# A change to a kernel

A Trainium2 kernel in raw Bass. Each change is traced through the code before it is run; then its result is given, and at the end why.

## The inputs

The reference program's inputs, by name, type and shape:

~~~text
x: float32 [16, 128, 128]
ctx_1024: float32 [16, 128, 128]
L0_attn_Wq: float32 [128, 128]
L0_attn_bq: float32 [128]
L0_attn_Wk: float32 [128, 128]
L0_attn_bk: float32 [128]
L0_attn_Wv: float32 [128, 128]
L0_attn_bv: float32 [128]
L0_attn_Wo: float32 [128, 128]
L0_attn_bo: float32 [128]
L0_attn_rel_k: float32 [41, 8]
L0_attn_rel_v: float32 [41, 8]
L0_xattn_Wq: float32 [128, 128]
L0_xattn_bq: float32 [128]
L0_xattn_Wk: float32 [128, 128]
L0_xattn_bk: float32 [128]
L0_xattn_Wv: float32 [128, 128]
L0_xattn_bv: float32 [128]
L0_xattn_Wo: float32 [128, 128]
L0_xattn_bo: float32 [128]
L0_ffn_router_w: float32 [128, 8]
L0_ffn_router_b: float32 [8]
L0_ffn_sw1: float32 [128, 256]
L0_ffn_sb1: float32 [256]
L0_ffn_sw2: float32 [256, 128]
L0_ffn_sb2: float32 [128]
L0_ffn_rw1: float32 [8, 128, 256]
L0_ffn_rb1: float32 [8, 256]
L0_ffn_rw2: float32 [8, 256, 128]
L0_ffn_rb2: float32 [8, 128]
~~~

## The kernel

This version passes the check below. Parts that the changes do not touch are left out, as marked.

~~~python
import concourse.bass as bass
from concourse import mybir
from contextlib import ExitStack
F32 = mybir.dt.float32
BF16 = mybir.dt.bfloat16
ACT = mybir.ActivationFunctionType
ALU = mybir.AluOpType
AXIS = mybir.AxisListType
P = 128
S = 128
E = 128
H = 16
HD = E // H
MAX_REL = 20
NREL = 2 * MAX_REL + 1
NB = 4
T = NB * S
HB = H * NB
HB_TILE = 8
TILE = HB_TILE * S
NT = HB // HB_TILE
BANK = 512
NQ = 4
QD = P // NQ
HQ = H // NQ
NEXP = 8
TOP_K = 2
HID = 256
NF = HID // P
NPC = 3
WIN = 2 * S - 1
WPAD = 256
EPS = 1e-5
TWO_ONES = 1.0019378662109375
SCALE = float(HD) ** -0.5
MASKED = -1.0e30
Q_PART = [0, 1, 2, 0, 1, 0]
K_PART = [0, 1, 0, 1, 0, 2]
NC = len(Q_PART)
KZ = 65
NSH = 3
KD2 = KZ + NSH
def runs(parts):
    out = []
    for c, p in enumerate(parts):
        if out and out[-1][1] + out[-1][2] == p and out[-1][0] + out[-1][2] == c:
            out[-1][2] += 1
        else:
            out.append([c, p, 1])
    return out
SCHEDULE = """
0load 1load 0xT 0q 0v 0k 0cT 0loadc 0st_q 0st_k 1xT 0ck 1q 0bias.0 0cv 0bias.1 0bias.2 0bias.3 0bias.4 0bias.5
0bias.6 0bias.7 0p1.0 0p1.1 0p1.2 0p1.3 0p1.4 0p1.5 0m.0 0p1.6 0p1.7 0p2.0 0m.1 0p2.1 0p2.2 0p2.3 0pv.0 0p2.4
0p2.5 0pv.1 0p2.6 0p2.7 0pvT.0 0pvT.1 0pv.2 1st_q 1k 0w2.0 0w2.1 0w2.2 0pv.3 0w2.3 0pvT.2 0pvT.3 0w2T.0 0w2T.1
0w2T.2 0w2T.3 1bias.0 1loadc 1bias.1 0X 0XT 1bias.2 1bias.3 0o 1bias.4 1bias.5 1v 0ln 0st_ck 1st_k 1bias.6
1bias.7 1p1.0 0x1T 0cq 1p1.1 1p1.2 0st_cq 1cT 1p1.3 1p1.4 2load 1m.0 0c1.0 0c1.1 0c1.2 0c1.3 1p2.0 1p2.1 0c1.4
2xT 0cm.0 1pv.0 1p2.2 0c1.5 1p2.3 0c1.6 0c1.7 0c2.0 0cm.1 0c2.1 1p1.5 0c2.2 1pvT.0 1p1.6 0cpv.0 0c2.3 1pv.1
1p1.7 0cpvT.0 0c2.4 0cpv.1 0c2.5 1m.1 0c2.6 2q 2st_q 0c2.7 0cpv.2 1pvT.1 0cpvT.1 1p2.4 1p2.5 0cpvT.2 0cpv.3
1p2.6 1p2.7 1cv 2loadc 0cpvT.3 0cX 1pv.2 1ck 1w2.0 0cXT 2k 1w2.1 1pv.3 1w2.2 0co 0cln 1pvT.2 1w2.3 1pvT.3
2bias.0 1w2T.0 2bias.1 1w2T.1 1w2T.2 1w2T.3 1X 0x2T 2v 0r 1XT 2bias.2 2bias.3 1o 2bias.4 2bias.5 2st_k 0g
2bias.6 1ln 2bias.7 0up.0 2p1.0 0up.1 1x1T 2p1.1 0up.2 0up.3 1st_ck 3load 1cq 0up.4 0dn.0 2p1.2 0up.5 2p1.3
0up.6 0dn.1 0up.7 2p1.4 0up.8 1st_cq 0dn.2 0up.9 0up.10 2m.0 1c1.0 0up.11 1c1.1 0dn.3 1c1.2 2p2.0 0dn.4 2cT
2p2.1 0up.12 1c1.3 0up.13 1c1.4 1cm.0 1c1.5 2ck 1c1.6 0up.14 0dn.5 1c2.0 0dn.6 1c2.1 0up.15 1c1.7 0up.16 2p1.5
0up.17 3loadc 1cm.1 1c2.2 2pv.0 1cpv.0 2p1.6 1c2.3 3xT 2p1.7 2pvT.0 1c2.4 3q 1c2.5 1cpv.1 2m.1 1c2.6 0dn.7
1cpvT.0 1c2.7 1cpv.2 2p2.2 1cpvT.1 2p2.3 1cpvT.2 2p2.4 1cpv.3 2p2.5 2cv 2p2.6 2p2.7 0dn.8 1cpvT.3 2pv.1 3st_q
2pv.2 2w2.0 2pvT.1 2pv.3 1cX 1cXT 0fln 2w2.1 1co 1cln 2w2.2 2pvT.2 2w2.3 2pvT.3 3v 2w2T.0 3k 2w2T.1 3bias.0
2w2T.2 1x2T 2w2T.3 3bias.1 2X 3bias.2 1r 2XT 2st_ck 1up.0 3bias.3 2o 3bias.4 1up.1 3bias.5 2ln 1g 3st_k 3bias.6
3bias.7 3p1.0 2x1T 1up.2 2cq 2st_cq 1up.3 1up.4 1up.5 3p1.1 1dn.0 3p1.2 1dn.1 3p1.3 1dn.2 1up.6 1up.7 1up.8
2c1.0 2c1.1 2c1.2 2c1.3 1up.9 3p1.4 2cm.0 2c1.4 1up.10 2c1.5 1dn.3 3cT 1up.11 2c1.6 2c2.0 1dn.4 2c1.7 2c2.1 3ck
1dn.5 2c2.2 2cpv.0 2c2.3 2cm.1 1up.12 3p1.5 1up.13 3p1.6 2cpvT.0 1up.14 1up.15 2cpv.1 2c2.4 3m.0 1dn.6 2c2.5
2c2.6 3p1.7 2cpvT.1 2c2.7 2cpv.2 3p2.0 3p2.1 3m.1 2cpvT.2 2cpv.3 3p2.2 1dn.7 2cX 2cpvT.3 3st_ck 1up.16 1up.17
3p2.3 3cv 2cXT 3p2.4 3pv.0 3p2.5 3p2.6 3pv.1 3p2.7 2co 1dn.8 3pvT.0 3pv.2 3w2.0 3pvT.1 3w2.1 2x2T 2cln 3pv.3
3w2.2 1fln 2r 3w2.3 3pvT.2 3pvT.3 3w2T.0 3w2T.1 3w2T.2 2up.0 3w2T.3 3X 2up.1 2up.2 2g 3XT 2up.3 3o 3ln 2up.4
2dn.0 2up.5 2dn.1 3x1T 2up.6 3cq 2up.7 2up.8 2dn.2 2dn.3 2up.9 2up.10 3st_cq 2up.11 2dn.4 2up.12 2dn.5 2up.13
3c1.0 3c1.1 2up.14 3c1.2 3c1.3 2up.15 3c1.4 3cm.0 2up.16 3c1.5 3c1.6 2dn.6 2up.17 3c2.0 3c1.7 2dn.7 3c2.1 3cm.1
3c2.2 3c2.3 3cpv.0 2dn.8 3c2.4 3c2.5 3cpv.1 3c2.6 3c2.7 3cpv.2 3cpvT.0 2fln 3cX 3cpvT.1 3cpv.3 3cpvT.2 3cpvT.3
# ... lines 77 to 79 left out
def steps(text):
    out = []
    for word in text.split():
        name, _, t = word[1:].partition(".")
        out.append((int(word[0]), name, int(t or 0)))
    return out
F_STEPS = {"xT", "q", "k", "v", "m", "pv", "w2", "pvT", "w2T", "XT", "o", "cT", "ck", "cv", "x1T", "cq", "cm",
           "cpv", "cpvT", "cXT", "co", "x2T", "r", "g", "up", "dn"}
S_STEPS = {"bias", "p1", "p2", "c1", "c2"}
def build(nc, x, ctx, sw, cw, rel_k, rel_v, router_w, router_b, sw1, sb1, sw2, sb2,
          rw1, rb1, rw2, rb2, rel_ext, spread, out):
    NCH = x.shape[0] // NB
# ... lines 92 to 94 left out
    ORDER = steps(SCHEDULE)
    WEIGHTS_AT = next(s for s in ORDER if s[1] in ("ck", "cv", "bias"))
    F_USES = [s for s in ORDER if s[1] in F_STEPS]
    S_USES = [s for s in ORDER if s[1] in S_STEPS]
    F_USE = {s: n for n, s in enumerate(F_USES)}
    S_USE = {s: n for n, s in enumerate(S_USES)}
    TR_READERS = {"xT": ("q", "k", "v"), "cT": ("ck", "cv"), "x1T": ("cq",), "XT": ("o",), "cXT": ("co",)}
    TR_USES = [s for s in ORDER if s[1] in TR_READERS]
    TR_LAST = {u: [s for s in ORDER if s[0] == u[0] and s[1] in TR_READERS[u[1]]][-1] for u in TR_USES}
    OT_USES = [s for s in ORDER if s[1] in ("pv", "cpv")]
    st = ExitStack()
    with st:
        def sb(name, shape, dt=F32):
            return st.enter_context(nc.sbuf_tensor(name, shape, dt))
        def sem(name):
            return st.enter_context(nc.semaphore(name))
# ... lines 111 to 116 left out
        rb_row = sb("rb_row", [P, NEXP])
        hb = sb("hb", [P, NEXP + 1, NF])
        ob = sb("ob", [NEXP + 1, E])
        w1 = sb("w1", [P, NEXP + 1, HID])
        w2 = sb("w2", [P, NEXP + 1, NF, E])
        wr = sb("wr", [P, NEXP])
        tri = sb("tri", [P, NEXP, NEXP])
        epst = sb("epst", [P, NB])
        halfm = sb("halfm", [P, NB])
        RK = sb("RK", [KZ, WPAD], BF16)
        RV = sb("RV", [P, S, HD])
        xin = [sb(f"xin{i}", [P, NB, E]) for i in range(2)]
        cin = sb("cin", [P, NB, E])
        TR = [sb(f"TR{i}", [P, T]) for i in range(2)]
        x2T = sb("x2T", [P, T])
        part = [sb(f"part{i}", [P, 3, T], BF16) for i in range(3)]
        rest = [sb(f"rest{i}", [P, T]) for i in range(2)]
        QS = [sb(f"QS{i}", [KD2, HB * S], BF16) for i in range(2)]
        KS = [sb(f"KS{i}", [KD2, HB * S], BF16) for i in range(2)]
        VA = [sb(f"VA{i}", [P, NB, H, HD + 1]) for i in range(2)]
        ST = sb("ST", [P, HB * S])
        onesr = sb("onesr", [KD2, P], BF16)
        PC = sb("PC", [P, NPC, TILE])
        MX = [sb(f"MX{i}", [P, HB * NQ]) for i in range(2)]
        NM = [sb(f"NM{i}", [P, 2, QD]) for i in range(2)]
        NR = [sb(f"NR{i}", [P, 2, QD]) for i in range(2)]
        MP = [sb(f"MP{i}", [P, NSH, 2, QD], BF16) for i in range(2)]
        OT = sb("OT", [P, 2 * BANK])
        OW = sb("OW", [P, H * S])
        X = [sb(f"X{i}", [P, NB, H, HD + 1]) for i in range(2)]
        Y = sb("Y", [P, NB, E])
# ... lines 148 to 160 left out
        HT = [sb(f"HT{i}", [P, NF, T]) for i in range(2)]
        wnat = OT[:, 0:8 * P].rearrange("p (w i) -> p w i", w=8)
        relx = OW[0:HD, 0:WPAD]
        relr = OW[0:HD, WPAD:2 * WPAD]
        relp = OW[0:HD, 2 * WPAD:2 * WPAD + 3 * WPAD // 2].bitcast(BF16).rearrange("d (p w) -> d p w", p=3)
        brows = OW[0:NQ, 4 * WPAD:4 * WPAD + E]
        cmp_, cmp2 = (rest[i][:, 0:NB * NEXP * NEXP].rearrange("p (b e j) -> p b e j", e=NEXP, j=NEXP) for i in range(2))
        rank = sb("rank", [P, NB, NEXP])
        ps_s = [st.enter_context(nc.psum_tensor(f"ps_s{i}", [P, TILE], F32)) for i in range(2)]
        ps_f = [st.enter_context(nc.psum_tensor(f"ps_f{i}", [P, BANK], F32)) for i in range(4)]
# ... lines 171 to 173 left out
        ld_e = sem("ld_e")
        ld_rel = sem("ld_rel")
        ext_done = sem("ext_done")
        ld_rk = sem("ld_rk")
        ld_rv = sem("ld_rv")
        ld_x = sem("ld_x")
        ld_c = sem("ld_c")
        c_pool = sem("c_pool")
        zeroed = [sem(f"zeroed{i}") for i in range(2)]
        ones = sem("ones")
        shift_ones = sem("shift_ones")
        rk_zero = sem("rk_zero")
        c_dve = sem("c_dve")
        rel_step = sem("rel_step")
        wt_ps = sem("wt_ps")
        wt_sb = sem("wt_sb")
        spread_out = {k: sem(f"spread_out_{k}") for k in ("q", "k", "ck", "cq")}
        s_full = sem("s_full")
        f_full = sem("f_full")
        T_ready = {k: sem(f"{k}_ready") for k in ("xT", "x1T", "x2T", "cT", "XT", "cXT")}
        hi_ready = {k: sem(f"hi_{k}") for k in ("q", "k", "ck", "cq")}
        rest_ready = {k: sem(f"rest_{k}") for k in ("q", "k", "ck", "cq")}
        mid_ready = {k: sem(f"mid_{k}") for k in ("q", "k", "ck", "cq")}
        low_ready = {k: sem(f"low_{k}") for k in ("q", "k", "ck", "cq")}
        stacked = {k: sem(f"stacked_{k}") for k in ("q", "k", "ck", "cq")}
        va_ready = [sem(f"va_ready{i}") for i in range(2)]
        bias_ready = sem("bias_ready")
# ... lines 201 to 229 left out
        AB = {"q": 0, "k": 0, "ck": 1, "cq": 1}
        def released(s):
            ch, what, t = s
            return {
# ... lines 234 to 246 left out
                "dn": lambda: (dn_done, (NEXP + 1) * ch + t + 1),
                "bias": lambda: (bias_ready, NT * ch + t + 1), "p1": lambda: (sum_ready, NT * ch + t + 1),
                "p2": lambda: (sc_ready, NT * ch + t + 1), "c1": lambda: (mx_ready[1], NT * ch + t + 1),
                "c2": lambda: (ex_ready, NT * ch + t + 1), "up": lambda: (ht_ready, N_UP * ch + t + 1),
            }[what]()
        R_STEPS = 9
        N_UP = (NEXP + 1) * NF
        def take_f(pe, s):
            n = F_USE[s]
            if n == 3:
                pe.wait_ge(c_dve, 6)
            if n >= 4:
                pe.wait_ge(*released(F_USES[n - 4]))
            return ps_f[n % 4]
        def take_s(pe, s):
            n = S_USE[s]
            if n >= 2:
                pe.wait_ge(*released(S_USES[n - 2]))
            return ps_s[n % 2]
        def done_f(e, s):
            e.wait_ge(f_full, F_USE[s] + 1)
            return ps_f[F_USE[s] % 4]
        def transposed(s):
            return TR[TR_USES.index(s) % 2]
        def ot_slot(s):
            return OT_USES.index(s) % 2 * BANK
        def done_s(e, s):
            e.wait_ge(s_full, S_USE[s] + 1)
            return ps_s[S_USE[s] % 2]
        block = st.enter_context(nc.Block())
        N_E = 10
        q_runs, k_runs = runs(Q_PART), runs(K_PART)
        N_RUNS = {"q": len(q_runs), "k": len(k_runs), "ck": len(k_runs), "cq": len(q_runs)}
        SLOT = {"q": 0, "k": 1, "ck": 2, "cq": 3}
        @block.sync
        def _(sp):
            def load_x(ch):
                if ch >= 2:
                    sp.wait_ge(y_ready[0], ch - 1)
                for b in range(NB):
                    sp.dma_start(xin[ch % 2][b * QD:(b + 1) * QD, :, :], xv[ch, b]).then_inc(ld_x, 16)
            def load_c(ch):
                if ch:
                    done_f(sp, (ch - 1, "cT", 0))
                sp.dma_start(cin[:, :, :], cv[ch]).then_inc(ld_c, 16)
# ... lines 292 to 294 left out
            sp.dma_start(relx[:, S - 1 - MAX_REL:S + MAX_REL], rel_k.rearrange("r d -> d r"),
                         allow_slow_non_contiguous=True).then_inc(ld_rel, 16)
            for i, (w, _) in enumerate(cw):
                sp.dma_start(wnat[:, 4 + i, :], w).then_inc(ld_w[1], 16)
            for i, b in enumerate([sw[2][1], sw[3][1], cw[2][1], cw[3][1]]):
                sp.dma_start(brow[:, i, :], b.rearrange("(o e) -> o e", o=1).broadcast_to([P, E])).then_inc(ld_br, 16)
            load_c(0)
            sp.wait_ge(rel_step, 5)
            sp.wait_ge(rk_zero, 1)
            for c in range(NC):
                sp.dma_start(RK[c * HD:(c + 1) * HD, :], relp[:, K_PART[c], :]).then_inc(ld_rk, 16)
            def load_relative_values():
                n_end = S - 1 - MAX_REL
                sp.dma_start(rel_ext[n_end:S + MAX_REL, :], rel_v).then_inc(ext_done, 16)
                sp.dma_start(rel_ext[0:n_end, :], rel_v[0:1, :].broadcast_to([n_end, HD])).then_inc(ext_done, 16)
                sp.dma_start(rel_ext[S + MAX_REL:WIN, :],
                             rel_v[NREL - 1:NREL, :].broadcast_to([n_end, HD])).then_inc(ext_done, 16)
                sp.wait_ge(ext_done, 48)
                win = bass.AP(rel_ext.tensor, 0, [[HD, P], [HD, S], [1, HD]])
                sp.dma_start(RV[:, :, :], win).then_inc(ld_rv, 16)
            def load_experts():
# ... lines 316 to 326 left out
                sp.dma_start(w2[:, NEXP, :, :], sw2.rearrange("(f p) d -> p f d", p=P)).then_inc(ld_e, 16)
                sp.dma_start(wr[:, :], router_w).then_inc(ld_e, 16)
            def spread_parts(ch, what):
                sp.wait_ge(low_ready[what], ch + 1)
                sp.dma_start(spread[4 * ch + SLOT[what]].rearrange("e p t -> p e t"),
                             part[min(SLOT[what], 2)][:, :, :]).then_inc(spread_out[what], 16)
            def stack(ch, what):
                a = AB[what]
                if ch == 0:
                    sp.wait_ge(zeroed[a], 2)
                sp.wait_ge(spread_out[what], 16 * (ch + 1))
                if ch:
                    done_s(sp, (ch - 1, "c2" if a else "p2", NT - 1))
                dst, rr = (QS[a], q_runs) if what in ("q", "cq") else (KS[a], k_runs)
                rows = spread[4 * ch + SLOT[what]].rearrange("e (d h) t -> (e d) (h t)", h=H)
                for c, p, n_ in rr:
                    sp.dma_start(dst[c * HD:(c + n_) * HD, :],
                                 rows[p * HD:(p + n_) * HD, :]).then_inc(stacked[what], 16)
            def shifts(ch, a, t):
                sp.wait_ge(mp_step[a], 4 * (2 * ch + t) + 4)
                for p in range(NSH):
                    dst = QS[a][KZ + p:KZ + p + 1, t * P * QD:(t + 1) * P * QD]
                    sp.dma_start(dst.rearrange("o (r i) -> o r i", i=QD), MP[a][:, p, t, :]).then_inc(shifted[a][t], 16)
            for ch, what, t in ORDER:
                if what == "load" and ch:
                    load_x(ch)
                elif what == "loadc" and ch:
                    load_c(ch)
                elif what in SLOT:
                    spread_parts(ch, what)
                elif what[0:3] == "st_":
                    stack(ch, what[3:])
                    if ch == 0 and what == "st_k":
                        load_relative_values()
                        load_experts()
                elif what in ("m", "cm"):
                    shifts(ch, int(what == "cm"), t)
                elif what == "fln":
                    sp.wait_ge(ln_ready[2], ch + 1)
                    for b in range(NB):
                        sp.dma_start(ov[ch, b], acc[b * QD:(b + 1) * QD, :, :]).then_inc(stored, 16)
            sp.wait_ge(stored, 16 * NB * NCH)
        @block.gpsimd
        def _(g):
            def zeros(a):
                nc.gpsimd.memset(QS[a][0:KD2, :].bitcast(F32), 0.0).then_inc(zeroed[a], 1)
                nc.gpsimd.memset(KS[a][0:KD2, :].bitcast(F32), 0.0).then_inc(zeroed[a], 1)
            nc.gpsimd.memset(ident[:, :], 0.0).then_inc(c_pool, 1)
            g.wait_ge(c_pool, 1)
            nc.gpsimd.affine_select(out=ident[:, :], in_=ident[:, :], compare_op=ALU.not_equal, fill=1.0,
                                    base=0, pattern=[[-1, P]], channel_multiplier=1).then_inc(c_pool, 1)
            nc.gpsimd.memset(RK[0:KZ, :], 0.0).then_inc(rk_zero, 1)
            zeros(0)
            nc.gpsimd.memset(onesr[:, :], 0.0).then_inc(shift_ones, 1)
            g.wait_ge(shift_ones, 1)
            nc.gpsimd.memset(onesr[64:KD2, :], 1.0).then_inc(shift_ones, 1)
            g.wait_ge(shift_ones, 2)
            nc.gpsimd.memset(tri[:, :, :], 1.0).then_inc(c_pool, 1)
            nc.gpsimd.memset(epst[:, :], EPS).then_inc(c_pool, 1)
            nc.gpsimd.memset(halfm[:, :], -0.5).then_inc(c_pool, 1)
            nc.gpsimd.memset(maskT[:, :, :], 0.0).then_inc(c_pool, 1)
            g.wait_ge(c_pool, 6)
            nc.gpsimd.affine_select(out=maskT[:, :, :], in_=maskT[:, :, :], compare_op=ALU.is_ge, fill=MASKED,
                                    base=0, pattern=[[0, 1], [1, S]], channel_multiplier=-1).then_inc(c_pool, 1)
            nc.gpsimd.affine_select(out=tri[:, :, :], in_=tri[:, :, :], compare_op=ALU.is_gt, fill=0.0,
                                    base=0, pattern=[[1, NEXP], [-1, NEXP]], channel_multiplier=0).then_inc(c_pool, 1)
            nc.gpsimd.tensor_copy(identb[:, :], ident[:, :]).then_inc(c_pool, 1)
            g.wait_ge(c_pool, 9)
            zeros(1)
            g.wait_ge(ld_br, 16 * 4)
            for ch, what, t in ORDER:
                if what in ("xT", "x1T"):
                    a = int(what == "x1T")
                    r = x1 if a else xin[ch % 2]
                    done_f(g, (ch, what, 0))
                    nc.gpsimd.tensor_tensor(r[:, :, :], r[:, :, :],
                                            brow[:, 2 * a + 1:2 * a + 2, :].broadcast_to([P, NB, E]),
                                            ALU.add).then_inc(res_ready[a], 1)
                elif what == "c2":
                    n = NT * ch + t
                    g.wait_ge(ex_ready, n + 1)
                    w = PC[:, n % NPC, :].rearrange("p (g q) -> p g q", q=S)
                    nc.gpsimd.affine_select(out=w, in_=w, compare_op=ALU.is_ge, fill=0.0, base=0,
                                            pattern=[[0, HB_TILE], [1, S]], channel_multiplier=-1).then_inc(pr_ready[1], 1)
                elif what in ("o", "co", "fln"):
                    k = ["o", "co", "fln"].index(what)
                    g.wait_ge(mv_ready[k], ch + 1)
                    nc.gpsimd.tensor_tensor(ve[k][:, :], mv[k][:, :, 1], epst[:, :], ALU.add).then_inc(ve_ready[k], 1)
                    g.wait_ge(ve_ready[k], ch + 1)
                    nc.gpsimd.tensor_tensor(rstd[k][:, :], ve[k][:, :], halfm[:, :], ALU.pow).then_inc(rstd_ready[k], 1)
        @block.tensor
        def _(pe):
            pe.wait_ge(c_pool, 2)
            def weights(a):
                pe.wait_ge(ld_w[a], 16 * 4)
                for i in range(4):
                    nc.tensor.transpose(ps_s[a][:, i * P:(i + 1) * P], wnat[:, 4 * a + i, :],
                                        ident[:, :]).then_inc(wt_ps, 1)
            weights(0)
            pe.wait_ge(ld_b, 16 * 4)
            nc.tensor.transpose(ps_f[3][:, 0:NQ], brows, ident[0:NQ, 0:NQ]).then_inc(wt_ps, 1)
            pe.wait_ge(c_dve, 5)
            def transposes(s, src):
                ps = take_f(pe, s)
                for b in range(NB):
                    last = nc.tensor.transpose(ps[:, b * S:(b + 1) * S], src(b), ident[:, :])
                last.then_inc(f_full, 1)
            def project(s, w, src):
                ps = take_f(pe, s)
                nc.tensor.matmul(ps[:, :], wT[:, w, :], src[:, :], start=True, stop=True).then_inc(f_full, 1)
            def rows(s, w, src):
                ps = take_f(pe, s)
                for b in range(NB):
                    last = nc.tensor.matmul(ps[:, b * E:(b + 1) * E], src[:, b * S:(b + 1) * S], wT[:, w, :],
                                            start=True, stop=True)
                last.then_inc(f_full, 1)
            def queries(a, kd, h, b):
                if a:
                    return QS[1][0:kd, (h * NB + b) * S:(h * NB + b + 1) * S]
                return QS[0][0:kd, h * NB * S:(h + 1) * NB * S].rearrange("k (q b) -> k q b", b=NB)[:, :, b]
            def scores(s, a, kd, masked):
                ps, t = take_s(pe, s), s[2]
                for half in range(2):
                    if masked:
                        nc.tensor.matmul(ps[:, half * BANK:(half + 1) * BANK], identb[:, :],
                                         maskT[:, :, :].broadcast_to([P, 4, S]), start=True, stop=False,
                                         skip_group_check=True)
                    for j in range(NB):
                        h = 2 * t + half
                        c = (h * NB + j) * S
                        o = (half * NB + j) * S
                        last = nc.tensor.matmul(ps[:, o:o + S], KS[a][0:kd, c:c + S], queries(a, kd, h, j),
                                                start=not masked and j == 0, stop=j == NB - 1, skip_group_check=True)
                last.then_inc(s_full, 1)
            def shift_rows(s):
                ps, t = take_s(pe, s), s[2]
                for half in range(2):
                    c = t * TILE + half * BANK
                    last = nc.tensor.matmul(ps[:, half * BANK:(half + 1) * BANK], onesr[:, :], QS[0][0:KD2, c:c + BANK],
                                            start=True, stop=True)
                last.then_inc(s_full, 1)
            def maxima(s, a):
                ch, _, t = s
                pe.wait_ge(mx_ready[a], NT * ch + NT // 2 * (t + 1))
                ps = take_f(pe, s)
                nc.tensor.transpose(ps[:, 0:P], MX[a][:, t * P:(t + 1) * P], ident[:, :]).then_inc(f_full, 1)
            def values(s, a, prob_of):
                ps = take_f(pe, s)
                for b in range(NB):
                    for j in range(HQ):
                        h = HQ * s[2] + j
                        last = nc.tensor.matmul(ps[j * QD:j * QD + HD + 1, b * S:(b + 1) * S], VA[a][:, b, h, :],
                                                prob_of(h, b), start=b == 0, stop=b == NB - 1,
                                                tile_position=(0, j * QD), skip_group_check=True)
                last.then_inc(f_full, 1)
            def to_tokens(s, src):
                ps = take_f(pe, s)
                for j in range(NQ):
                    last = nc.tensor.transpose(ps[:, j * P:(j + 1) * P], src(j), ident[:, :])
                last.then_inc(f_full, 1)
# ... lines 487 to 489 left out
            for s in ORDER:
# ... lines 491 to 505 left out
                elif what in ("q", "k", "v"):
# ... lines 507 to 509 left out
                    if what == "v":
                        rows(s, 2, transposed((ch, "xT", 0)))
                    else:
                        project(s, "qk".index(what), transposed((ch, "xT", 0)))
                elif what in ("ck", "cv"):
                    if ch == 0:
                        pe.wait_ge(wt_sb, 5)
                    pe.wait_ge(T_ready["cT"], ch + 1)
                    if what == "ck":
                        project(s, 5, transposed((ch, "cT", 0)))
                    else:
                        rows(s, 6, transposed((ch, "cT", 0)))
                elif what == "cq":
                    pe.wait_ge(T_ready["x1T"], ch + 1)
                    project(s, 4, transposed((ch, "x1T", 0)))
                elif what == "bias":
                    if t == 0:
                        pe.wait_ge(wt_sb, 5)
                        pe.wait_ge(stacked["q"], 16 * N_RUNS["q"] * (ch + 1))
                        pe.wait_ge(ld_rk, 16 * NC)
                    ps = take_s(pe, s)
                    for j in range(S // NT):
                        q = t * (S // NT) + j
                        last = nc.tensor.matmul(ps[:, j * HB:(j + 1) * HB], RK[:, S - 1 - q:2 * S - 1 - q],
                                                qs_q[:, :, q, :], start=True, stop=True)
                    last.then_inc(s_full, 1)
                elif what == "p1":
                    if t == 0:
                        pe.wait_ge(stacked["k"], 16 * N_RUNS["k"] * (ch + 1))
                    scores(s, 0, KZ, False)
                elif what in ("m", "cm"):
                    maxima(s, int(what == "cm"))
                elif what == "p2":
                    if t % (NT // 2) == 0:
                        pe.wait_ge(shifted[0][t // (NT // 2)], 16 * NSH * (ch + 1))
                    if ch == 0:
                        pe.wait_ge(shift_ones, 2)
                    shift_rows(s)
                elif what == "c1":
                    if t == 0:
                        pe.wait_ge(ones, 1)
                        pe.wait_ge(c_pool, 9)
                        pe.wait_ge(stacked["ck"], 16 * N_RUNS["ck"] * (ch + 1))
                        pe.wait_ge(stacked["cq"], 16 * N_RUNS["cq"] * (ch + 1))
                    scores(s, 1, KZ, True)
                elif what == "c2":
                    if t % (NT // 2) == 0:
                        pe.wait_ge(shifted[1][t // (NT // 2)], 16 * NSH * (ch + 1))
                    scores(s, 1, KD2, False)
                elif what in ("pv", "cpv"):
                    a = int(what == "cpv")
                    pe.wait_ge(va_ready[a], ch + 1)
                    pe.wait_ge(pr_ready[a], NT * ch + 2 * t + 2)
                    values(s, a, (lambda h, b: pc_h[:, (NT * ch + h // 2) % NPC, h % 2, b, :]) if a else (lambda h, b: st_q[:, 2 * h + b // 2, :, b % 2]))
                elif what == "w2":
                    pe.wait_ge(pr_ready[0], NT * (ch + 1))
# ... lines 566 to 568 left out
                    for jj in range(QD // NQ):
                        j = t * (QD // NQ) + jj
                        for a in range(NQ):
                            q = a * QD + j
                            last = nc.tensor.matmul(ps[a * QD:a * QD + HD, jj * HB:(jj + 1) * HB],
                                                    RV[:, S - 1 - q, :], st_q[:, :, q, :],
                                                    start=jj == 0, stop=jj == QD // NQ - 1,
# ... lines 576 to 588 left out
                elif what in ("o", "co"):
                    a = int(what == "co")
                    pe.wait_ge(T_ready["cXT" if a else "XT"], ch + 1)
                    rows(s, 4 * a + 3, transposed((ch, "cXT" if a else "XT", 0)))
                elif what == "r":
# ... lines 594 to 627 left out
        def _(act):
# ... lines 629 to 633 left out
            def weights(a):
                act.wait_ge(wt_ps, 5 * a + 4)
                src = ps_s[a][:, 0:BANK].rearrange("p (w o) -> p w o", w=4)
                nc.scalar.copy(wT[:, 4 * a:4 * a + 2, :].rearrange("p w (d h) -> p w d h", h=H),
                               src[:, 0:2, :].rearrange("p w (h d) -> p w d h", h=H)).then_inc(wt_sb, 1)
                nc.scalar.copy(wT[:, 4 * a + 2:4 * a + 4, :], src[:, 2:4, :]).then_inc(wt_sb, 1)
            weights(0)
            act.wait_ge(wt_ps, 5)
            nc.scalar.copy(bcol[:, :], ps_f[3][:, 0:NQ]).then_inc(wt_sb, 1)
            act.wait_ge(wt_sb, 3)
            for s in ORDER:
                ch, what, t = s
                if s == WEIGHTS_AT:
                    weights(1)
                if what in ("xT", "x1T", "x2T", "cT", "XT", "cXT"):
                    dst = x2T if what == "x2T" else transposed(s)
                    ps = done_f(act, s)
                    if what == "x2T" and ch:
                        done_f(act, (ch - 1, "up", N_UP - 1))
                    if what != "x2T" and TR_USES.index(s) >= 2:
                        done_f(act, TR_LAST[TR_USES[TR_USES.index(s) - 2]])
                    if what in ("xT", "x1T"):
                        nc.scalar.copy(dst[:, :].rearrange("p (b a j) -> p b a j", b=NB, a=NQ),
                                       ps[:, :].rearrange("p (a b j) -> p b a j", a=NQ, b=NB)).then_inc(T_ready[what], 1)
                    else:
                        nc.scalar.copy(dst[:, :], ps[:, :]).then_inc(T_ready[what], 1)
                elif what in SLOT:
                    ps = done_f(act, s)
                    i = min(SLOT[what], 2)
                    if what == "cq":
                        act.wait_ge(stacked["ck"], 16 * N_RUNS["ck"] * (ch + 1))
                    elif ch:
                        k = {"q": "q", "k": "k", "ck": "cq"}[what]
                        act.wait_ge(stacked[k], 16 * N_RUNS[k] * ch)
                    b = ["q", "k", "cq", "ck"].index(what)
                    hi, src = part[i][:, 0, :], ps[:, :]
                    if what == "q":
                        hi, src = hi.rearrange("p (q b) -> p q b", b=NB), src.rearrange("p (b q) -> p q b", b=NB)
                    nc.scalar.activation(hi, src, ACT.Identity, bias=bcol[:, b:b + 1]).then_inc(hi_ready[what], 1)
                    act.wait_ge(rest_ready[what], ch + 1)
                    nc.scalar.copy(part[i][:, 1, :], rest[int(what in ("k", "ck"))][:, :]).then_inc(mid_ready[what], 1)
                elif what == "bias":
                    ps = done_s(act, s)
                    if t == 0 and ch:
                        done_f(act, (ch - 1, "pv", NQ - 1))
                        done_f(act, (ch - 1, "w2", NQ - 1))
                    nq = S // NT
                    dst = ST[:, :].rearrange("p (c q b) -> p c q b", q=S, b=2)[:, :, t * nq:(t + 1) * nq, :]
                    nc.scalar.copy(dst, ps[:, :].rearrange("p (q c b) -> p c q b", q=nq, b=2)).then_inc(bias_ready, 1)
                elif what == "p2":
                    act.wait_ge(sc_ready, NT * ch + t + 1)
                    w = ST[:, t * TILE:(t + 1) * TILE]
                    nc.scalar.activation(w, w, ACT.Exp, scale=SCALE).then_inc(pr_ready[0], 1)
                elif what == "c2":
                    ps = done_s(act, s)
                    n = NT * ch + t
                    if n >= NPC:
                        c_, t_ = divmod(n - NPC, NT)
                        done_f(act, (c_, "cpv", t_ // 2))
                    nc.scalar.activation(PC[:, n % NPC, :], ps[:, :], ACT.Exp, scale=SCALE).then_inc(ex_ready, 1)
                elif what in ("pv", "cpv"):
                    ps = done_f(act, s)
                    n = OT_USES.index(s)
                    if n >= 2:
# ... lines 698 to 702 left out
                elif what == "w2":
                    ps = done_f(act, s)
                    if ch:
                        done_f(act, (ch - 1, "w2T", NQ - 1))
                    nj = QD // NQ
                    nc.scalar.copy(OW[:, :].rearrange("p (g j) -> p g j", j=QD)[:, :, t * nj:(t + 1) * nj],
                                   ps[:, :].rearrange("p (j g) -> p g j", j=nj)).then_inc(ow_ready, 1)
                elif what in ("pvT", "cpvT"):
                    a = int(what == "cpvT")
                    ps = done_f(act, s)
                    if ch:
                        act.wait_ge(X_ready[a], ch)
                    nc.scalar.copy(X[a][:, :, HQ * t:HQ * (t + 1), :],
                                   ps[:, :].rearrange("p (a h d) -> p a h d", a=NQ, h=HQ)[:, :, :, 0:HD + 1]
                                   ).then_inc(xu_ready[a], 1)
                elif what == "r":
                    act.wait_ge(lg_ready, ch + 1)
                    nc.scalar.activation(prob[:, :, :], lg[:, :, :], ACT.Exp).then_inc(exp_ready, 1)
                elif what == "up":
                    e, f = (t // NF - 1) % (NEXP + 1), t % NF
                    n = ch * (NEXP + 1) + t // NF
                    ps = done_f(act, s)
                    if n >= 2:
                        c_, t_ = divmod(n - 2, NEXP + 1)
                        done_f(act, (c_, "dn", t_))
                    nc.scalar.activation(HT[n % 2][:, f, :], ps[:, :], ACT.Gelu,
                                         bias=hb[:, e, f:f + 1]).then_inc(ht_ready, 1)
        @block.vector
        def _(v):
            def one_rows():
                v.wait_ge(zeroed[1], 2)
                nc.vector.memset(KS[1][64:KD2, :].bitcast(F32), TWO_ONES).then_inc(ones, 1)
            def by_bank(w):
                return w.rearrange("p (c q b) -> p c q b", q=S, b=2)
            for a in range(2):
                nc.vector.memset(VA[a][:, :, :, HD:HD + 1], 1.0).then_inc(c_dve, 1)
            for i in range(2):
                nc.vector.memset(gw[i][:, :, NEXP:NEXP + 1], 1.0).then_inc(c_dve, 1)
            for i in range(3):
                last = nc.vector.memset(ps_f[i][:, :], 0.0)
            last.then_inc(c_dve, 1)
            v.wait_ge(ld_rel, 16)
            n_end = S - 1 - MAX_REL
            nc.vector.tensor_copy(relx[:, 0:n_end], relx[:, n_end:n_end + 1].broadcast_to([HD, n_end]))
            nc.vector.tensor_copy(relx[:, S + MAX_REL:WPAD],
                                  relx[:, S + MAX_REL - 1:S + MAX_REL].broadcast_to([HD, WPAD - S - MAX_REL])).then_inc(rel_step, 1)
            v.wait_ge(rel_step, 1)
            nc.vector.tensor_copy(relp[:, 0, :], relx).then_inc(rel_step, 1)
            v.wait_ge(rel_step, 2)
            nc.vector.tensor_tensor(relr, relx, relp[:, 0, :], ALU.subtract).then_inc(rel_step, 1)
            v.wait_ge(rel_step, 3)
            nc.vector.tensor_copy(relp[:, 1, :], relr).then_inc(rel_step, 1)
            v.wait_ge(rel_step, 4)
            nc.vector.tensor_tensor(relp[:, 2, :], relr, relp[:, 1, :], ALU.subtract).then_inc(rel_step, 1)
            v.wait_ge(wt_sb, 3)
            nc.vector.memset(ps_f[3][:, :], 0.0).then_inc(c_dve, 1)
            v.wait_ge(ld_br, 16 * 4)
            def flat(a):
                return a[:, :, :].rearrange("p b e -> p (b e)")
            def statistics(k, ch, y):
                for b in range(NB):
                    last = nc.vector.bn_stats(stats[k][:, b, :], y[:, b, :])
                last.then_inc(st_ready[k], 1)
                v.wait_ge(st_ready[k], ch + 1)
                for b in range(NB):
                    last = nc.vector.bn_aggr(mv[k][:, b, :], stats[k][:, b, :])
                last.then_inc(mv_ready[k], 1)
            def normalise(k, ch, y, o):
                v.wait_ge(rstd_ready[k], ch + 1)
                for b in range(NB):
                    last = nc.vector.tensor_scalar(o[:, b, :], y[:, b, :], mv[k][:, b, 0:1], rstd[k][:, b:b + 1],
                                                   ALU.subtract, ALU.mult)
                last.then_inc(ln_ready[k], 1)
            def rest_free(s, k):
                before = [u for u in ORDER[:ORDER.index(s)] if u[1] in (("q", "cq", "r"), ("k", "ck", "r"))[k]]
                if before and before[-1][1] == "r":
                    v.wait_ge(r_step, R_STEPS * (before[-1][0] + 1))
                elif before:
                    v.wait_ge(low_ready[before[-1][1]], before[-1][0] + 1)
            for s in ORDER:
                ch, what, t = s
                if what in SLOT:
                    ps = done_f(v, s)
                    rest_free(s, int(what in ("k", "ck")))
                    i = min(SLOT[what], 2)
                    v.wait_ge(hi_ready[what], ch + 1)
                    k = int(what in ("k", "ck"))
                    b = ["q", "k", "cq", "ck"].index(what)
                    left, src, hi = rest[k][:, :], ps[:, :], part[i][:, 0, :]
                    if what == "q":
# ... lines 793 to 799 left out
                elif what in ("v", "cv"):
                    a = int(what == "cv")
                    ps = done_f(v, s)
                    if ch:
                        done_f(v, (ch - 1, "cpv" if a else "pv", NQ - 1))
                    nc.vector.tensor_tensor(VA[a][:, :, :, 0:HD],
                                            ps[:, :].rearrange("p (b h d) -> p b h d", b=NB, h=H),
                                            brow[:, 2 * a:2 * a + 1, :].rearrange("p o (h d) -> p o h d", h=H)
                                            .broadcast_to([P, NB, H, HD]), ALU.add).then_inc(va_ready[a], 1)
                elif what == "bias" and ch == 0 and t == 0:
                    one_rows()
                elif what == "p1":
                    ps = done_s(v, s)
                    if t == 0:
                        v.wait_ge(bias_ready, NT * (ch + 1))
                    w = ST[:, t * TILE:(t + 1) * TILE]
                    nc.vector.tensor_tensor(by_bank(w), ps[:, :].rearrange("p (c b q) -> p c q b", b=2, q=S), by_bank(w),
                                            ALU.add).then_inc(sum_ready, 1)
                    v.wait_ge(sum_ready, NT * ch + t + 1)
                    nc.vector.tensor_reduce(MX[0][:, t * 32:(t + 1) * 32], w.rearrange("p (c i) -> p c i", i=QD),
# ... lines 820 to 824 left out
                elif what in ("m", "cm"):
# ... lines 826 to 831 left out
                    if ch:
                        v.wait_ge(shifted[a][t], 16 * NSH * ch)
                    nc.vector.tensor_copy(MP[a][:, 0, t, :], NM[a][:, t, :]).then_inc(mp_step[a], 1)
                    v.wait_ge(mp_step[a], 4 * n + 1)
# ... lines 836 to 850 left out
                elif what in ("X", "cX"):
# ... lines 852 to 857 left out
                    v.wait_ge(rl_ready[a], ch + 1)
                    nc.vector.tensor_tensor(Y[:, :, :].rearrange("p b (h d) -> p b h d", h=H), X[a][:, :, :, 0:HD], den.broadcast_to([P, NB, H, HD]), ALU.mult).then_inc(X_ready[a], 1)
                elif what in ("o", "co"):
                    a = int(what == "co")
                    ps = done_f(v, s)
                    v.wait_ge(res_ready[a], ch + 1)
                    nc.vector.tensor_tensor(flat(Y), ps[:, :], flat(x1 if a else xin[ch % 2]), ALU.add).then_inc(y_ready[a], 1)
                    v.wait_ge(y_ready[a], ch + 1)
                    statistics(a, ch, Y)
# ... lines 867 to 882 left out
                    def over(a):
                        return a[:, :].rearrange("p (b o) -> p b o", o=1).broadcast_to([P, NB, NEXP])
# ... lines 885 to 930 left out
_ATTN = ["Wq", "bq", "Wk", "bk", "Wv", "bv", "Wo", "bo"]
_INS = (["x", "ctx_1024"] + [f"L0_attn_{n}" for n in _ATTN] + ["L0_attn_rel_k", "L0_attn_rel_v"]
        + [f"L0_xattn_{n}" for n in _ATTN]
        + [f"L0_ffn_{n}" for n in ["router_w", "router_b", "sw1", "sb1", "sw2", "sb2", "rw1", "rb1", "rw2", "rb2"]])
def kernel(**inputs):
# ... lines 936 to 940 left out
    for name in _INS:
        a = np.ascontiguousarray(inputs[name])
        arrays[f"in_{name}"] = a
        ap[name] = nc.dram_tensor(f"in_{name}", a.shape, mybir.dt.from_np(a.dtype), kind="ExternalInput").ap()
    shape = inputs["x"].shape
    out = nc.dram_tensor("out_x", shape, mybir.dt.float32, kind="ExternalOutput").ap()
    rel_ext = nc.dram_tensor("rel_v_by_distance", (WIN, HD), mybir.dt.float32, kind="Internal").ap()
    spread = nc.dram_tensor("parts_by_head", (4 * (shape[0] // NB), 3, E, T), mybir.dt.bfloat16, kind="Internal").ap()
    def layer(p):
        return [(ap[f"{p}_W{n}"], ap[f"{p}_b{n}"]) for n in "qkvo"]
# ... lines 951 to 957 left out
~~~

## The check

Each version is built for the chip and then run in the instruction-level simulator with its race detector on. The run must end, and the outputs must be finite and agree with the reference within bounds. A version can fail by a data race, a semaphore race, a deadlock, NaN or inf, wrong values, a read of memory that it has not written, or a refusal by the build. The simulator fills memory that was never written with NaN and refuses most reads of bytes that still belong to an earlier tile.

## Change 1, to the kernel above

~~~diff
--- before.py
+++ after.py
@@ -37,17 +37,11 @@
 Q_PART = [0, 1, 2, 0, 1, 0]
 K_PART = [0, 1, 0, 1, 0, 2]
 NC = len(Q_PART)
-KZ = 65
 NSH = 3
-KD2 = KZ + NSH
-def runs(parts):
-    out = []
-    for c, p in enumerate(parts):
-        if out and out[-1][1] + out[-1][2] == p and out[-1][0] + out[-1][2] == c:
-            out[-1][2] += 1
-        else:
-            out.append([c, p, 1])
-    return out
+KZ = P - NSH
+KD2 = P
+ROW_STEP = P // HD
+ROW_AT = [c // 2 + ROW_STEP // 2 * (c % 2) for c in range(NC)]
 SCHEDULE = """
 0load 1load 0xT 0q 0v 0k 0cT 0loadc 0st_q 0st_k 1xT 0ck 1q 0bias.0 0cv 0bias.1 0bias.2 0bias.3 0bias.4 0bias.5
 0bias.6 0bias.7 0p1.0 0p1.1 0p1.2 0p1.3 0p1.4 0p1.5 0m.0 0p1.6 0p1.7 0p2.0 0m.1 0p2.1 0p2.2 0p2.3 0pv.0 0p2.4
@@ -123,7 +117,7 @@
         tri = sb("tri", [P, NEXP, NEXP])
         epst = sb("epst", [P, NB])
         halfm = sb("halfm", [P, NB])
-        RK = sb("RK", [KZ, WPAD], BF16)
+        RK = sb("RK", [P, WPAD], BF16)
         RV = sb("RV", [P, S, HD])
         xin = [sb(f"xin{i}", [P, NB, E]) for i in range(2)]
         cin = sb("cin", [P, NB, E])
@@ -180,7 +174,6 @@
         ld_c = sem("ld_c")
         c_pool = sem("c_pool")
         zeroed = [sem(f"zeroed{i}") for i in range(2)]
-        ones = sem("ones")
         shift_ones = sem("shift_ones")
         rk_zero = sem("rk_zero")
         c_dve = sem("c_dve")
@@ -275,8 +268,6 @@
             return ps_s[S_USE[s] % 2]
         block = st.enter_context(nc.Block())
         N_E = 10
-        q_runs, k_runs = runs(Q_PART), runs(K_PART)
-        N_RUNS = {"q": len(q_runs), "k": len(k_runs), "ck": len(k_runs), "cq": len(q_runs)}
         SLOT = {"q": 0, "k": 1, "ck": 2, "cq": 3}
         @block.sync
         def _(sp):
@@ -302,7 +293,7 @@
             sp.wait_ge(rel_step, 5)
             sp.wait_ge(rk_zero, 1)
             for c in range(NC):
-                sp.dma_start(RK[c * HD:(c + 1) * HD, :], relp[:, K_PART[c], :]).then_inc(ld_rk, 16)
+                sp.dma_start(RK[ROW_AT[c]:P:ROW_STEP, :], relp[:, K_PART[c], :]).then_inc(ld_rk, 16)
             def load_relative_values():
                 n_end = S - 1 - MAX_REL
                 sp.dma_start(rel_ext[n_end:S + MAX_REL, :], rel_v).then_inc(ext_done, 16)
@@ -337,11 +328,11 @@
                 sp.wait_ge(spread_out[what], 16 * (ch + 1))
                 if ch:
                     done_s(sp, (ch - 1, "c2" if a else "p2", NT - 1))
-                dst, rr = (QS[a], q_runs) if what in ("q", "cq") else (KS[a], k_runs)
+                dst, parts = (QS[a], Q_PART) if what in ("q", "cq") else (KS[a], K_PART)
                 rows = spread[4 * ch + SLOT[what]].rearrange("e (d h) t -> (e d) (h t)", h=H)
-                for c, p, n_ in rr:
-                    sp.dma_start(dst[c * HD:(c + n_) * HD, :],
-                                 rows[p * HD:(p + n_) * HD, :]).then_inc(stacked[what], 16)
+                for c, p in enumerate(parts):
+                    sp.dma_start(dst[ROW_AT[c]:P:ROW_STEP, :],
+                                 rows[p * HD:(p + 1) * HD, :]).then_inc(stacked[what], 16)
             def shifts(ch, a, t):
                 sp.wait_ge(mp_step[a], 4 * (2 * ch + t) + 4)
                 for p in range(NSH):
@@ -370,17 +361,17 @@
         def _(g):
             def zeros(a):
                 nc.gpsimd.memset(QS[a][0:KD2, :].bitcast(F32), 0.0).then_inc(zeroed[a], 1)
-                nc.gpsimd.memset(KS[a][0:KD2, :].bitcast(F32), 0.0).then_inc(zeroed[a], 1)
+                nc.gpsimd.memset(KS[a][:, :].bitcast(F32), TWO_ONES if a else 0.0).then_inc(zeroed[a], 1)
             nc.gpsimd.memset(ident[:, :], 0.0).then_inc(c_pool, 1)
             g.wait_ge(c_pool, 1)
             nc.gpsimd.affine_select(out=ident[:, :], in_=ident[:, :], compare_op=ALU.not_equal, fill=1.0,
                                     base=0, pattern=[[-1, P]], channel_multiplier=1).then_inc(c_pool, 1)
-            nc.gpsimd.memset(RK[0:KZ, :], 0.0).then_inc(rk_zero, 1)
+            nc.gpsimd.memset(RK[:, :], 0.0).then_inc(rk_zero, 1)
             zeros(0)
-            nc.gpsimd.memset(onesr[:, :], 0.0).then_inc(shift_ones, 1)
+            nc.gpsimd.memset(onesr[:, :], 1.0).then_inc(shift_ones, 1)
             g.wait_ge(shift_ones, 1)
-            nc.gpsimd.memset(onesr[64:KD2, :], 1.0).then_inc(shift_ones, 1)
-            g.wait_ge(shift_ones, 2)
+            nc.gpsimd.affine_select(out=onesr[:, :], in_=onesr[:, :], compare_op=ALU.is_ge, fill=0.0,
+                                    base=-KZ, pattern=[[0, P]], channel_multiplier=1).then_inc(shift_ones, 1)
             nc.gpsimd.memset(tri[:, :, :], 1.0).then_inc(c_pool, 1)
             nc.gpsimd.memset(epst[:, :], EPS).then_inc(c_pool, 1)
             nc.gpsimd.memset(halfm[:, :], -0.5).then_inc(c_pool, 1)
@@ -525,17 +516,17 @@
                 elif what == "bias":
                     if t == 0:
                         pe.wait_ge(wt_sb, 5)
-                        pe.wait_ge(stacked["q"], 16 * N_RUNS["q"] * (ch + 1))
+                        pe.wait_ge(stacked["q"], 16 * NC * (ch + 1))
                         pe.wait_ge(ld_rk, 16 * NC)
                     ps = take_s(pe, s)
                     for j in range(S // NT):
                         q = t * (S // NT) + j
-                        last = nc.tensor.matmul(ps[:, j * HB:(j + 1) * HB], RK[:, S - 1 - q:2 * S - 1 - q],
+                        last = nc.tensor.matmul(ps[:, j * HB:(j + 1) * HB], RK[0:KZ, S - 1 - q:2 * S - 1 - q],
                                                 qs_q[:, :, q, :], start=True, stop=True)
                     last.then_inc(s_full, 1)
                 elif what == "p1":
                     if t == 0:
-                        pe.wait_ge(stacked["k"], 16 * N_RUNS["k"] * (ch + 1))
+                        pe.wait_ge(stacked["k"], 16 * NC * (ch + 1))
                     scores(s, 0, KZ, False)
                 elif what in ("m", "cm"):
                     maxima(s, int(what == "cm"))
@@ -547,10 +538,9 @@
                     shift_rows(s)
                 elif what == "c1":
                     if t == 0:
-                        pe.wait_ge(ones, 1)
                         pe.wait_ge(c_pool, 9)
-                        pe.wait_ge(stacked["ck"], 16 * N_RUNS["ck"] * (ch + 1))
-                        pe.wait_ge(stacked["cq"], 16 * N_RUNS["cq"] * (ch + 1))
+                        pe.wait_ge(stacked["ck"], 16 * NC * (ch + 1))
+                        pe.wait_ge(stacked["cq"], 16 * NC * (ch + 1))
                     scores(s, 1, KZ, True)
                 elif what == "c2":
                     if t % (NT // 2) == 0:
@@ -661,10 +651,10 @@
                     ps = done_f(act, s)
                     i = min(SLOT[what], 2)
                     if what == "cq":
-                        act.wait_ge(stacked["ck"], 16 * N_RUNS["ck"] * (ch + 1))
+                        act.wait_ge(stacked["ck"], 16 * NC * (ch + 1))
                     elif ch:
                         k = {"q": "q", "k": "k", "ck": "cq"}[what]
-                        act.wait_ge(stacked[k], 16 * N_RUNS[k] * ch)
+                        act.wait_ge(stacked[k], 16 * NC * ch)
                     b = ["q", "k", "cq", "ck"].index(what)
                     hi, src = part[i][:, 0, :], ps[:, :]
                     if what == "q":
@@ -729,9 +719,6 @@
                                          bias=hb[:, e, f:f + 1]).then_inc(ht_ready, 1)
         @block.vector
         def _(v):
-            def one_rows():
-                v.wait_ge(zeroed[1], 2)
-                nc.vector.memset(KS[1][64:KD2, :].bitcast(F32), TWO_ONES).then_inc(ones, 1)
             def by_bank(w):
                 return w.rearrange("p (c q b) -> p c q b", q=S, b=2)
             for a in range(2):
@@ -806,8 +793,6 @@
                                             ps[:, :].rearrange("p (b h d) -> p b h d", b=NB, h=H),
                                             brow[:, 2 * a:2 * a + 1, :].rearrange("p o (h d) -> p o h d", h=H)
                                             .broadcast_to([P, NB, H, HD]), ALU.add).then_inc(va_ready[a], 1)
-                elif what == "bias" and ch == 0 and t == 0:
-                    one_rows()
                 elif what == "p1":
                     ps = done_s(v, s)
                     if t == 0:
~~~

### Trace

1. Hunks in order.
 - Constants: `KZ` goes 65 to P - NSH = 125 and `KD2` 68 to 128. `runs` is dropped; `ROW_STEP` = 128 // 8 = 16 and `ROW_AT` are new.
 - `RK` becomes [128, 256] BF16.
 - Semaphore `ones` goes; `q_runs`, `k_runs` and `N_RUNS` go.
 - The RK load and `stack` write rows `ROW_AT[c]:P:ROW_STEP`, one DMA per part.
 - `zeros`: KS[1] is filled with `TWO_ONES`, KS[0] with 0.0, over all partitions.
 - RK memset covers all rows; `onesr` becomes memset 1.0 plus an `affine_select`.
 - PE: bias reads `RK[0:KZ]`; `stacked` waits become 16 * NC; c1 loses the `ones` wait.
 - ACT: `stacked` waits become 16 * NC.
 - Vector: `one_rows` and its call go.

2. Row map. HD = 128 // 16 = 8, NC = 6. `c // 2 + 8 * (c % 2)` gives 0, 8, 1, 9, 2, 10. Slice 0:128:16 is rows 0, 16, ..., 112, eight rows; 8:128:16 ends at 120; 10:128:16 is 10, 26, ..., 122, again eight. Offsets modulo 16 are six different values, so no two parts share a row. The highest row is 122, below KZ = 125. The three shift rows `KZ + p` are 125, 126, 127. No overlap and nothing out of bounds.

3. Do the three users of the map agree? For part c and component d, RK puts `relp[d, K_PART[c], :]` at row ROW_AT[c] + 16d. `rows` is "(e d) (h t)", so `rows[p * HD:(p + 1) * HD]` holds d = 0..7 of part p, and row d goes to ROW_AT[c] + 16d in QS and KS. With c = 3: QS rows 9, 25, ..., 121 hold part 0, and KS and RK the same rows with part K_PART[3] = 1. The contraction pairs the same six products as the old contiguous rows, in another order of the sum. The order within fp32 accumulation is harmless.

4. Is a stepped partition slice legal for a DMA? The Trainium skill's SBUF page requires a step of exactly one row in dim 0 for compute engine operands. These are SP DMAs. The skill's DMA page warns of non-leading dims that step whole partitions; here the step of 16 rows is in dim 0, and the later dim is a contiguous run of 8192 or 256 elements inside the row. Shapes are [8, 8192] against [8, 8192], and [8, 256] against [8, 256] for RK. The warning does not reach this form. All compute readers still take `0:KZ`, `0:kd` or whole tensors, one row per step.

5. Counts. Each `stack` call issues six DMAs of 16, so stacked rises by 96 per chunk. For ch = 0 PE waits 16 * 6 * 1 = 96, ch = 1 waits 192, the fourth chunk 384. RK also has six DMAs and `ld_rk` is awaited at 96. ACT's reuse of `part` waits 96 * ch, or 96 * (ch + 1) for cq after ck. Each is the full count of all DMAs issued so far, so no partial sum can satisfy it. The next chunk's stack of q waits its `spread_out`, which follows ACT's wait on the earlier full count; no later DMA can fill in for an earlier one.

6. Rows not filled by parts: are they written and harmless?
 QS[0] and QS[1] are zeroed over 0:128 by `QS[a][0:KD2, :]`. KS[0] is zero everywhere. KS[1] is `TWO_ONES`, a pair of BF16 ones, so unfilled rows such as 3..7 hold 1.0. In c1, kd = 125, those rows meet QS[1] zeros and add 0. In c2, kd = 128, rows 125..127 give 1.0 times the shift parts, as wanted, and the other unfilled rows still give 0. RK's unfilled rows are 0 after the memset over all partitions. In p1, KS[0] zeros meet QS[0] zeros. No unwritten byte is read, provided the shift rows are in place for c2 and p2.

7. Could c1 or p1 of a later chunk be disturbed by stale shift rows of the preceding chunk? QS rows 125..127 keep old values, but `scores(s, 0, KZ, False)` and `scores(s, 1, KZ, True)` stop at row 124. The bias matmul uses `RK[0:KZ]` against `qs_q`, whose definition is among the left-out lines; before, RK had KZ partitions, so its partner was of KZ rows, and it is untouched by the diff. No visible read reaches them.

8. `onesr`. The memset of 1.0 increments `shift_ones` to 1; `g.wait_ge(shift_ones, 1)` precedes the in-place select, which meets the GpSimd warning about consecutive Pool instructions. The select's value is -125 + partition + 0 * i; it is at least 0 only for 125, 126, 127, so those keep 1.0 and the others take fill 0.0. The pattern [[0, 128]] matches the 128 columns, and the start partition is 0. The removed `g.wait_ge(shift_ones, 2)` guarded nothing later: following Pool instructions touch tri, epst, halfm, maskT. PE still waits `shift_ones` 2 before the first p2. Then `shift_rows` contracts 128 rows of onesr with QS[0]: 1.0 times the three shift parts only.

9. Removed `ones` and `one_rows`. Who orders the KS[1] fill before the parts and before c1? In `stack`, with a = 1 and ch = 0, `sp.wait_ge(zeroed[a], 2)` waits for both the QS[1] and KS[1] memsets, and only then issues the DMAs; c1 at t = 0 waits `stacked["ck"]` and `stacked["cq"]` at 96. So memset, DMA, matmul form a chain. A full-height fill by Pool cannot overwrite parts, because zeros(1) runs once, before the ORDER loop. The shift DMAs into QS[1] follow the stack on SP and the `mp_step` wait, so they come after the memset too.

10. The same block also gave Vector a wait on `zeroed[1]`, which followed Pool's `c_pool` work. Does Vector rely on it for `tri`? The router lines are partly left out. However, Vector's `normalise` waits `rstd_ready[k]`, an increment by Pool after `g.wait_ge(c_pool, 9)`, and layer norms 0 and 1 precede the router in each chunk. The tri memset and select are among those nine increments, so the order remains. The printed Vector work between 0bias.0 and 0ln otherwise reads PE, ACT, Pool and DMA products with their own waits.

11. Reuse between chunks. `done_s(sp, (ch - 1, "c2" or "p2", NT - 1))` awaits the last score group of the earlier chunk before QS or KS is rewritten. For a = 0, bias and p1 precede the last p2 on PE, and matmuls complete in program order. The interleaved row writes of two DMAs of one stack touch disjoint rows, so their lack of mutual order is no conflict.

12. Build. QS and KS keep 16 KiB per partition, RK 512 B, onesr 256 B; a taller tensor takes no more bytes per partition. K = 125 and K = 128 fit the 128-row array, and lhsT and rhs both have the same height, starting at partition 0. The memsets start at partition 0, and the bitcast sizes are even. `runs`, `N_RUNS` and `ones` have no remaining use in the printed lines.

13. Weighing. No fault was found. The riskiest new access is the DMA `dst[ROW_AT[c]:P:ROW_STEP, :]` into KS[1] after the ones fill: it closes by `sp.wait_ge(zeroed[a], 2)`, by distinct residues 0, 8, 1, 9, 2, 10, and by a step held in dim 0. The rest of the risk is a tool that judges interleaved rows by their outer span, on which the Trainium skill does not say. The forecast is a pass.

Verdict before the run: it passes the check (chance of passing: 86 in 100).

### Result

The version passed the check.

## Why change 1 passed

A near version failed with a data race:

~~~text
RaceCondition: Serialization hazard (Pool instruction with Q7 core 0 writing SBUF partitions 96-111 then Pool instruction with Q7 core 6 writing SBUF partitions 96-111): the earlier instruction is Pool instruction #22 and engine Pool is only synchronized with Pool instructions through #21 when the current instruction issues; two Q7 cores both reading, or both writing, the same 16 SBUF partitions at the same time can corrupt data and hang the Pool engine (seen on trn2 hardware). Make the Pool engine wait for the earlier instruction's completion before it issues the current one.
Earlier instruction:
[cut]
~~~

From that version to this one:

~~~diff
--- before.py
+++ after.py
@@ -325,5 +325,5 @@
                 a = AB[what]
                 if ch == 0:
-                    sp.wait_ge(zeroed[a], 2 + a)
+                    sp.wait_ge(zeroed[a], 2)
                 sp.wait_ge(spread_out[what], 16 * (ch + 1))
                 if ch:
@@ -362,10 +362,5 @@
             def zeros(a):
                 nc.gpsimd.memset(QS[a][0:KD2, :].bitcast(F32), 0.0).then_inc(zeroed[a], 1)
-                if a:
-                    nc.gpsimd.memset(KS[a][0:96, :].bitcast(F32), 0.0).then_inc(zeroed[a], 1)
-                    g.wait_ge(zeroed[a], 2)
-                    nc.gpsimd.memset(KS[a][96:P, :].bitcast(F32), TWO_ONES).then_inc(zeroed[a], 1)
-                else:
-                    nc.gpsimd.memset(KS[a][:, :].bitcast(F32), 0.0).then_inc(zeroed[a], 1)
+                nc.gpsimd.memset(KS[a][:, :].bitcast(F32), TWO_ONES if a else 0.0).then_inc(zeroed[a], 1)
             nc.gpsimd.memset(ident[:, :], 0.0).then_inc(c_pool, 1)
             g.wait_ge(c_pool, 1)
~~~

The weakest place is the fill of `KS[1]`, whose rows 125 to 127 must hold ones for the shifts. It holds because one memset over `KS[a][:, :]` starts at partition 0. The parts' DMAs then wait for both fills of `QS[1]` and `KS[1]`.

The near version filled `KS[a][96:P, :]` separately. By the settled fact that Q7 cores count from the operand's start partition, core 0 writes 96-111 there. It waited `zeroed[a]` at 2 before that memset, but nothing on Pool waited for it afterwards. The next Pool compute instruction is the residual add of `0xT` into `xin[0]`, from partition 0, so core 6 writes 96-111. Its waits, `ld_br` and `f_full`, say nothing about the memset.

The message gives the cores and partitions, #22 and a sync only through #21. The earlier one can only be that memset, as no other Pool operand starts at partition 96.

The deciding rule comes from the message: two Q7 cores may not both write the same 16 partitions unsynchronised, even in different tensors. With every printed Pool operand starting at partition 0, core k keeps its own 16 partitions. In the kernel before change 1, `onesr[64:KD2, :]` also started off 0, and `g.wait_ge(shift_ones, 2)` protected it.

On a chip. No chip run of this version is shown, and a pass in the simulator leaves that open.

The trace in hindsight. The outcome was right; the decisive fact, step 12's "The memsets start at partition 0", was noted only as a build matter and never tied to the Q7 core map.

Step 8 is false where it says the removed wait "guarded nothing later". Before the change, core 0 wrote partitions 64 to 67 of `onesr`, and the next memset, of `tri`, has core 4 on 64 to 79. The wait kept those apart. It became unneeded because the new `affine_select` starts at 0.

Step 7 leaned on the unprinted `qs_q`, and step 10 on unprinted router lines and `normalise` calls. The pass settles for the simulator step 13's doubt about interleaved rows being judged by their outer span.

To carry over. To carry over: when a change moves the start partition of a Pool operand, or removes a Pool wait beside such an operand, map the Q7 cores from each start and require a completion wait or an explicit drain wherever two otherwise unsynchronised Pool instructions have different cores both reading, or both writing, the same 16 partitions, even in unrelated tensors.
